# A change to a kernel

A Trainium2 kernel in raw Bass. Each change is traced through the code before it is run; then its result is given, and at the end why.

## The kernel

This version passes the check below. Parts that the changes do not touch are left out, as marked.

~~~python
import concourse.bass as bass
from concourse import mybir
from concourse.alu_op_type import AluOpType as ALU
def spend(eng, sem, n=1):
    eng.sem_inc(sem, -n)
def graph_layers(nc, at, x_rows, x_cols, t_col, b_t, w1, w1_t, b1_c, w2, bias_rows, l1_w, l2_w, l3_w,
                 ident, rank_mats, out):
    f32, f32r, bf16, u16 = mybir.dt.float32, mybir.dt.float32r, mybir.dt.bfloat16, mybir.dt.uint16
    ACT = mybir.ActivationFunctionType
    AX = mybir.AxisListType.X
    P = 128
    D = x_cols.shape[0]
    N = x_cols.shape[1]
    BLK = 1024
    NB = N // BLK
    G = N // P
    Q = BLK // P
    NQ = 4
    SUB = Q // NQ
    RING = 4
    HALF = 512
    HID = w1.shape[1]
    HC = HID // P
# ... lines 24 to 29 left out
    def place(name, shape, dt, at_byte=None):
        size = 4 if dt in (f32, f32r) else 2
        for n in shape[1:]:
            size *= n
        off = (at_off[0] + 31) // 32 * 32 if at_byte is None else at_byte
        if at_byte is None:
            at_off[0] = off + size
        return nc.alloc_sbuf_tensor_at(name, shape, dt, offset=off), off
    T, T_at = place("T", [P, 2, G, P], f32r)
    SV, SV_at = place("SV", [P, N], f32)
    O, _ = place("O", [P, G, D], f32)
# ... lines 41 to 52 stand in the diff
    comb4, _ = place("comb4", [P, D], f32)
    w02, _ = place("w02", [D, D], f32)
    l2w_sb, _ = place("l2w_sb", [D, 2 * D], f32)
    l3w_sb, _ = place("l3w_sb", [D, D], f32)
    ones_st, _ = place("ones_st", [P, P], f32r)
    zst, _ = place("zst", [P, P], bf16)
    zmv, _ = place("zmv", [P, HALF], bf16)
    rank_b, _ = place("rank_b", [P, 2, P], bf16)
    bias, _ = place("bias", [P, 4, D], f32)
    RS, _ = place("RS", [P, G], f32)
    RD, _ = place("RD", [P, G], f32)
    st1, _ = place("st1", [P, Q], f32)
# ... lines 65 to 77 stand in the diff
    Wt, _ = place("Wt", [P, 2, BLK], u16, lo_at)
    assert at_off[0] <= nc.sbuf_usable_end, at_off
    sem = nc.alloc_semaphore
    raw_ready = [sem(f"raw_ready{k}") for k in range(NQ)]
    raw_free = [sem(f"raw_free{k}") for k in range(NQ)]
    hi_ready = [sem(f"hi_ready{b}") for b in range(RING)]
    hi_free = [sem(f"hi_free{b}") for b in range(RING)]
# ... lines 85 to 92 stand in the diff
    ut_ready = sem("ut_ready")
    fin_ready = sem("fin_ready")
    fin2_ready = sem("fin2_ready")
    xo_ready, xr_pe = sem("xo_ready"), sem("xr_pe")
    v_ready = sem("v_ready")
    tp_ready = sem("tp_ready")
    tt_ready = sem("tt_ready")
    var_ready, sd_ready = sem("var_ready"), sem("sd_ready")
    dve_chain, pool_chain = sem("dve_chain"), sem("pool_chain")
# ... lines 102 to 112 stand in the diff
    r_ready = [sem(f"r_ready{k}") for k in range(2)]
    w_ready = [sem(f"w_ready{k}") for k in range(2)]
    w_free = [sem(f"w_free{k}") for k in range(2)]
    o_done, o_free = sem("o_done"), sem("o_free")
    out_ready, out_free, out_all = sem("out_ready"), sem("out_free"), sem("out_all")
    PSAB = nc.alloc_psum_tensor("PSAB", [P, 4, HALF], f32)
    PSA = PSAB[:, 0:2, :].rearrange("p h n -> p (h n)")
    PSB = PSAB[:, 2:4, :].rearrange("p h n -> p (h n)")
    PSF = nc.alloc_psum_tensor("PSF", [P, Q, P], f32)
    PST = nc.alloc_psum_tensor("PST", [P, BLK], f32)[:]
    PSF_flat = PSF[:].rearrange("p q n -> p (q n)")
    def ph(slot):
        return slice(D * slot, D * slot + D)
    def u_slot(k):
        return (k - 1) % 2
# ... lines 128 to 163 stand in the diff
                for k, q in enumerate(quarters):
                    sp.wait_ge(raw_free[k], 1)
# ... lines 166 to 178 stand in the diff
                with sp.Fori(0, NB) as o:
# ... lines 180 to 185 stand in the diff
                spend(pool, pool_chain)
            nc.gpsimd.memset(T[:, 0, :, ph(1)].bitcast(f32), 1.0)
            nc.gpsimd.memset(T[:, 1, :, ph(1)].bitcast(f32), 0.0)
            nc.gpsimd.memset(ones_st[:, ph(0)].bitcast(f32), 0.0)
            nc.gpsimd.memset(ones_st[:, ph(1)].bitcast(f32), 1.0)
            nc.gpsimd.memset(zst[:], 0.0)
            nc.gpsimd.memset(zmv[:], 0.0)
            link(nc.gpsimd.memset(pick1[:], 0.0))
            link(nc.gpsimd.memset(pick1[D:D + 1, D:D + 1], 1.0))
            pool.sem_inc(pool_const, 1)
        @block.scalar
# ... lines 197 to 221 stand in the diff
                for s in range(SUB):
                    b = (q * SUB + s) % RING
                    act.wait_ge(hi_free[b], 1)
# ... lines 225 to 238 stand in the diff
                if k == 1:
                    act.wait_ge(b_done, 1)
                    spend(act, b_done)
                    nc.scalar.copy(UT[:], PSB).then_inc(b_free, 1)
                    nc.scalar.copy(SV[v, cols], PSA[v, :]).then_inc(evac_done, 1)
                else:
                    act.wait_ge(a_done, 1)
                    spend(act, a_done)
                    nc.scalar.copy(UT[u, :], PSA[u, :]).then_inc(evac_done, 1)
                    if k < 5:
                        nc.scalar.copy(SV[v, cols], PSA[v, :]).then_inc(a_free, 1)
            def transposed(k, stage):
                if (k, stage) in ((5, 0), (5, 2), (1, 2)):
                    act.wait_ge(tp_ready, 1)
                    spend(act, tp_ready)
                    nc.scalar.copy(TT[:], PST[0:D, :]).then_inc(tt_ready, 1)
            def roots(k):
                for _ in range({1: 1, 2: 0, 3: 0, 4: 1, 5: 2}[k]):
# ... lines 257 to 269 stand in the diff
                    spend(act, v_ready)
# ... lines 271 to 298 stand in the diff
                with act.Fori(0, NB) as o:
                    for n in range(Q):
                        b = n % 2
                        act.wait_ge(r_ready[b], 1)
                        spend(act, r_ready[b])
                        act.wait_ge(w_free[b], 1)
                        spend(act, w_free[b])
                        nc.scalar.activation(Wt[:, b, :], (PSF_flat, PST)[b], ACT.Relu, scale=-128.0,
                                             bias=relu_bias[:, 0:1]).then_inc(w_ready[b], 1)
# ... lines 308 to 310 left out
                act.wait_ge(out_ready, 1)
                spend(act, out_ready)
                act.dma_start(out[bass.ds(I, 1)].rearrange("o p q d -> (o p) q d"), xr[:]).then_inc(out_all, 16)
                act.wait_ge(out_all, 16)
                act.sem_inc(out_all, -16)
                act.sem_inc(out_free, 1)
        @block.vector
        def _(dve):
            def link(ins):
                ins.then_inc(dve_chain, 1)
                dve.wait_ge(dve_chain, 1)
                spend(dve, dve_chain)
            def rows(col):
                return col.unsqueeze(2).broadcast_to([P, Q, D])
            def feats(row):
                return row.unsqueeze(1).broadcast_to([P, Q, D])
            for b in range(RING):
# ... lines 328 to 358 stand in the diff
                        b = (q * SUB + s) % RING
                        dve.wait_ge(hi_ready[b], 1)
                        spend(dve, hi_ready[b])
                        dve.wait_ge(lo_free[b], 1)
                        spend(dve, lo_free[b])
                        ins = tt(lo[:, b], raw[:, q, s], hi[:, b].bitcast(f32), ALU.subtract)
                        if s < SUB - 1:
                            ins.then_inc(lo_ready[b], 1)
                        else:
                            ins.then_inc(lo_done, 1)
                    dve.wait_ge(lo_done, 1)
                    spend(dve, lo_done)
                    dve.sem_inc(lo_ready[b], 1)
                    dve.sem_inc(raw_free[q], 1)
            def add_partial(k, I):
                u = ph(u_slot(k))
                dve.wait_ge(evac_done, 1)
                spend(dve, evac_done)
                if k == 1:
                    tt(UT[u, :], UT[u, :], PSA[u, :], ALU.add).then_inc(ut_ready, 1)
                else:
                    tt(UT[u, :], UT[u, :], SV[u, bass.ds(I * BLK, BLK)], ALU.add).then_inc(ut_ready, 1)
            def add_diagonal(k, I):
                if k > 1:
# ... lines 383 to 401 stand in the diff
                        ins.then_inc(xo_ready, 1)
                    else:
                        link(ins)
            def write_v(k, I):
# ... lines 406 to 426 stand in the diff
                    tt(O[:, g, :], O[:, g, :], f1, ALU.add)
                elif k == 3:
                    link(tt(xr[:], f0, xo[:], ALU.subtract))
                    write_v(k, I)
# ... lines 431 to 455 stand in the diff
                if k == 1:
                    link(ts(RD[:, g], RS[:, g], 1.0, 1.0, ALU.add, ALU.max))
                    nc.vector.reciprocal(RD[:, g], RD[:, g])
                    dve.wait_ge(fin2_ready, 1)
                    spend(dve, fin2_ready)
                    link(tt(O[:, g, :], xr[:], PSF[:, :, 0:D], ALU.add))
                    link(tt(O[:, g, :], O[:, g, :], feats(bias[:, 1, :]), ALU.add))
                elif k == 5:
                    s1, s2, s3 = S_ov[:, 0, g, P:P + D], S_ov[:, 0, g, P + D:2 * P], S_ov[:, 1, g, P:P + D]
                    dve.wait_ge(fin2_ready, 1)
                    spend(dve, fin2_ready)
                    link(ts(sq[:], PSF[:, :, 0:D], SCALE, None, ALU.mult))
                    link(copy(s1, sq[:]))
# ... lines 469 to 502 stand in the diff
            with dve.Fori(0, NB) as I:
                g = bass.ds(I * Q, Q)
                link(nc.vector.memset(M[:, 0, :], 0.0))
                with dve.Fori(0, NB) as o:
                    for k in range(NQ):
                        dve.wait_ge(raw_ready[k], 16)
                        spend(dve, raw_ready[k], 16)
                        for n in (k * SUB, k * SUB + 1):
# ... lines 511 to 513 left out
                            stt(M[:, new, :], raw[:, k, SUB - 1 - n % 2, :], 0.0, M[:, old, :],
                                ALU.not_equal, ALU.add).then_inc(lo_done, 1)
                            dve.wait_ge(lo_done, 1)
                            spend(dve, lo_done)
                            dve.sem_inc(m_ready[n % 2], 1)
                        dve.sem_inc(raw_free[k], 1)
# ... lines 520 to 522 left out
                spend(dve, out_free)
                link(nc.vector.tensor_reduce(
                    xr[:].rearrange("p (a b) d -> p a b d", b=2),
                    PSAB[:, :, 0:6 * D].rearrange("p a (b t d) -> p a b d t", b=2, t=3), AX, ALU.add))
# ... lines 527 to 533 stand in the diff
            def small(dst, lhs, rhs, **kw):
# ... lines 535 to 574 stand in the diff
                        n_lo = 2 * len(terms)
                        terms += [(bank, w_hi, hi), (bank, w_lo, hi)]
                        terms += [(sums_bank, ones_st[:], hi)] * (sums_bank is not None)
                        for n in range(2 * len(terms)):
                            dst, w, src = terms[n // 2]
                            cols = slice(n % 2 * HALF, (n % 2 + 1) * HALF)
# ... lines 581 to 587 stand in the diff
                                ins.then_inc(hi_free[b], 1)
            def zeros(bank, start):
                for h in range(2):
                    last = mm(bank[:, h * HALF:(h + 1) * HALF], zst[:], zmv[:], start=start, stop=not start)
                return last
            def transpose(src):
# ... lines 594 to 610 stand in the diff
                    last = small(PSF[:, :, 0:D], UT[u, :], comb4[u, :])
                else:
                    pe.wait_ge(tt_ready, 1)
                    spend(pe, tt_ready)
                    for q in range(Q):
                        mm(PSF[:, q, :], TT[:, q * P:(q + 1) * P], l2w_sb[:], start=True, stop=False)
# ... lines 617 to 660 stand in the diff
                    last.then_inc(b_done, 1)
                else:
# ... lines 663 to 672 stand in the diff
            ranks = (PSF_flat, PST)
            def rank(n):
                b, old, new = n % 2, n % 4, (n + 1) % 4
                pe.wait_ge(m_ready[b], 1)
                spend(pe, m_ready[b])
                terms = [(0, new, h) for h in range(2)] + [(1, old, h) for h in range(2)]
                for i, (m, src, h) in enumerate(terms):
                    ins = mm(ranks[b][:, h * HALF:(h + 1) * HALF], rank_b[:, m, :],
                             M[:, src, h * HALF:(h + 1) * HALF], start=i < 2, stop=i >= 2)
                    if i == 0:
                        ins.then_inc(m_free[(n - 1) % 4], 1)
                    elif i == 3:
                        ins.then_inc(r_ready[b], 1)
            def weigh(n, J):
                b = n % 2
                pe.wait_ge(w_ready[b], 1)
                spend(pe, w_ready[b])
                g = J * Q + (Q - 1 - n)
                for q in range(Q):
                    last = mm(PSAB[:, q // 2, (q % 2) * 3 * D:(q % 2 + 1) * 3 * D],
                              Wt[:, b, q * P:(q + 1) * P].bitcast(bf16), S[:, bass.ds(g, 1), :].rearrange(
                                  "p o n -> p (o n)"), start=False, stop=False)
                last.then_inc(w_free[b], 1)
            def bounds(start):
                for a in range(4):
                    last = mm(PSAB[:, a, 0:6 * D], zst[:], zmv[:, 0:6 * D], start=start, stop=not start)
                return last
            with pe.Fori(0, NB) as I:
# ... lines 701 to 713 stand in the diff
def lay_out(x, adj, L0_gnn_t, L0_gnn_B, L0_gnn_W1, L0_gnn_b1, L0_gnn_W2, L0_gnn_b2, L1_gnn_weights,
            L1_gnn_bias, L2_gnn_W, L2_gnn_b, L3_gnn_weight, L3_gnn_bias):
    import numpy as np
    P, BLK = 128, 1024
    c = np.ascontiguousarray
    x, adj = np.asarray(x), np.asarray(adj)
    N, D = x.shape
    NB, Q = N // BLK, BLK // P
    w1 = np.asarray(L0_gnn_W1)
    HID = w1.shape[1]
    later = np.tril(np.ones((P, P), np.float32), -1) - 127 * np.eye(P, dtype=np.float32)
    return {
        "at": c(adj.reshape(NB, BLK, NB, 4, Q // 4, P).transpose(0, 2, 3, 5, 4, 1)).reshape(
            NB * NB * 4, P, (Q // 4) * BLK),
        "x_rows": c(x.reshape(N // P, P, D).transpose(1, 0, 2)),
# ... lines 729 to 747 left out
def kernel(**inputs):
# ... lines 749 to 752 left out
    N, D = inputs["x"].shape
# ... lines 754 to 757 left out
~~~

## The check

Each version is built for the chip and then run in the instruction-level simulator with its race detector on. The run must end, and the outputs must be finite and agree with the reference within bounds. A version can fail by a data race, a semaphore race, a deadlock, NaN or inf, wrong values, a read of memory that it has not written, or a refusal by the build. The simulator fills memory that was never written with NaN and refuses most reads of bytes that still belong to an earlier tile.

## Change 1, to the kernel above

~~~diff
--- before.py
+++ after.py
@@ -41,12 +41,17 @@
     raw, raw_at = place("raw", [P, NQ, SUB, BLK], f32)
     hi, hi_at = place("hi", [P, RING, BLK], f32r)
     lo, lo_at = place("lo", [P, RING, BLK], f32r)
-    st, _ = place("st", [P, NQ, 2, SUB, P], f32r)
-    UT, _ = place("UT", [P, BLK], f32)
+    st, _ = place("st", [P, 2, 2, SUB, P], f32r)
+    UT, UT_at = place("UT", [P, BLK], f32)
     TT, _ = place("TT", [D, BLK], f32)
     xr, _ = place("xr", [P, Q, D], f32)
-    sq, _ = place("sq", [P, Q, D], f32)
-    xo, _ = place("xo", [P, Q, D], f32)
+    hT, hT_at = place("hT", [P, HC, BLK], f32)
+    xo, _ = place("xo", [P, Q, D], f32, hT_at + 4 * BLK)
+    sq, _ = place("sq", [P, Q, D], f32, hT_at + 4 * BLK + 4 * Q * D)
+    w1_sb, _ = place("w1_sb", [D, HID], f32)
+    w2_sb, _ = place("w2_sb", [P, HC, D], f32)
+    bt_sb, _ = place("bt_sb", [D, D], f32)
+    hb_sb, _ = place("hb_sb", [P, 3, HC], f32)
     eye, _ = place("eye", [P, P], f32)
     pick1, _ = place("pick1", [P, D + 1], f32)
     comb, _ = place("comb", [P, 2 * D], f32)
@@ -65,13 +70,8 @@
     st2, _ = place("st2", [P, Q], f32)
     st3, _ = place("st3", [P, Q], f32)
     relu_bias, _ = place("relu_bias", [P, 1], f32)
-    hT, _ = place("hT", [P, HC, BLK], f32, hi_at)
-    w1_sb, _ = place("w1_sb", [D, HID], f32, lo_at)
-    w2_sb, _ = place("w2_sb", [P, HC, D], f32, lo_at + 4 * HID)
-    bt_sb, _ = place("bt_sb", [D, D], f32, lo_at + 4 * HID + 4 * HC * D)
-    hb_sb, _ = place("hb_sb", [P, 3, HC], f32, lo_at + 4 * HID + 4 * HC * D + 4 * D)
-    l1w_sb, _ = place("l1w_sb", [P, 4, D], f32, lo_at + 8192)
-    rank_f, _ = place("rank_f", [P, 2, P], f32, hi_at + 4 * HC * BLK)
+    l1w_sb, _ = place("l1w_sb", [P, 4, D], f32, UT_at)
+    rank_f, _ = place("rank_f", [P, 2, P], f32, UT_at + 16 * D)
     S_ov, _ = place("S_ov", [P, 2, G, 2 * P], bf16, T_at)
     S, _ = place("S", [P, G, 3 * D], bf16, SV_at)
     M, _ = place("M", [P, 4, BLK], bf16, hi_at)
@@ -85,8 +85,8 @@
     lo_done = sem("lo_done")
     lo_ready = [sem(f"lo_ready{b}") for b in range(RING)]
     lo_free = [sem(f"lo_free{b}") for b in range(RING)]
-    st_ready = [sem(f"st_ready{k}") for k in range(NQ)]
-    st_free = [sem(f"st_free{k}") for k in range(NQ)]
+    st_ready = [sem(f"st_ready{k}") for k in range(2)]
+    st_free = [sem(f"st_free{k}") for k in range(2)]
     b_done, b_free = sem("b_done"), sem("b_free")
     a_done, a_free = sem("a_done"), sem("a_free")
     evac_done = sem("evac_done")
@@ -102,11 +102,10 @@
     c_hid, c_x, c_rest = sem("c_hid"), sem("c_x"), sem("c_rest")
     c_hid2, c_rest2 = sem("c_hid2"), sem("c_rest2")
     h_ready, tanh_ready = sem("h_ready"), sem("tanh_ready")
+    x_ready = sem("x_ready")
     hb_ready = sem("hb_ready")
-    pre_fin, pre_free = sem("pre_fin"), sem("pre_free")
-    const_ready = sem("const_ready")
     pool_const = sem("pool_const")
-    pre_done = sem("pre_done")
+    t_start, const_ready = sem("t_start"), sem("const_ready")
     s_copied = sem("s_copied")
     m_ready = [sem(f"m_ready{k}") for k in range(2)]
     m_free = [sem(f"m_free{k}") for k in range(4)]
@@ -128,36 +127,29 @@
     def block_of(k, r):
         return r if k % 2 else NB - 1 - r
     def sweep_rows(eng, k, row):
-        row(k, 0, None if k == 1 else (k - 1, block_of(k - 1, NB - 1)), k == 1, False)
-        last = NB - 1 if k == 1 else NB
-        if last > 1:
-            with eng.Fori(1, last) as r:
-                row(k, r, (k, block_of(k, r - 1)), k == 1, True)
+        row(k, 0, None if k == 1 else (k - 1, block_of(k - 1, NB - 1)), k == 1, False, False)
+        if k > 1 or NB > 2:
+            row(k, 1, (k, block_of(k, 0)), k == 1, False, True)
+        if NB > (3 if k == 1 else 2):
+            with eng.Fori(2, NB - 1 if k == 1 else NB) as r:
+                row(k, r, (k, block_of(k, r - 1)), k == 1, True, True)
         if k == 1:
-            row(k, NB - 1, (k, block_of(k, NB - 2)), False, True)
-    def units(eng, k, r, upper, unit):
-        if upper:
-            with eng.Fori(r + 1, NB) as J:
+            row(k, NB - 1, (k, block_of(k, NB - 2)), False, NB > 2, True)
+    def above(eng, r, unit):
+        with eng.Fori(r + 1, NB) as J:
+            unit(J)
+    def older_units(eng, k, r, unit):
+        if k % 2:
+            with eng.Fori(0, r - 1) as J:
                 unit(J)
         else:
-            with eng.Fori(0, r) as o:
-                unit(o if k % 2 else NB - 1 - o)
+            with eng.Fori(0, r - 1) as o:
+                unit(NB - 1 - o)
     with nc.Block() as block:
         @block.sync
         def _(sp):
-            for dst, src in ((w1_sb, w1), (w2_sb, w2), (bt_sb, b_t)):
-                sp.dma_start(dst[:], src).then_inc(c_hid, 16)
-            for n, src in enumerate((w1_t, b1_c, t_col)):
-                sp.dma_start(hb_sb[:, n, :], src).then_inc(c_hid2, 16)
-            sp.dma_start(SV[0:D, :], x_cols).then_inc(c_x, 16)
-            sp.dma_start(O[:], x_rows).then_inc(c_rest, 16)
-            sp.dma_start(bias[:], bias_rows).then_inc(c_rest, 16)
-            for lo_p in (0, D):
-                sp.dma_start(l1w_sb[lo_p:lo_p + D], l1_w).then_inc(c_rest, 16)
-            sp.dma_start(eye[:], ident).then_inc(c_rest, 16)
-            sp.dma_start(l2w_sb[:], l2_w).then_inc(c_rest2, 16)
-            sp.dma_start(l3w_sb[:], l3_w).then_inc(c_rest2, 16)
-            sp.dma_start(rank_f[:], rank_mats).then_inc(c_rest2, 16)
+            sp.dma_start(O[:], x_rows).then_inc(c_x, 16)
+            sp.dma_start(bias[:], bias_rows).then_inc(c_x, 16)
             for k in range(NQ):
                 sp.sem_inc(raw_free[k], 1)
             def load(I, J, quarters=range(NQ)):
@@ -166,13 +158,15 @@
                     spend(sp, raw_free[k])
                     sp.dma_start(raw[:, k], at[bass.ds((I * NB + J) * NQ + q, 1)].rearrange(
                         "o p (s i) -> (o p) s i", s=SUB)).then_inc(raw_ready[k], 16)
-            def row(k, r, prev, upper, off):
+            def row(k, r, prev, upper, older, newest):
                 I = block_of(k, r)
                 load(I, I)
                 if upper:
-                    units(sp, k, r, True, lambda J: load(I, J))
-                if off:
-                    units(sp, k, r, False, lambda J: load(I, J))
+                    above(sp, r, lambda J: load(I, J))
+                if older:
+                    older_units(sp, k, r, lambda J: load(I, J))
+                if newest:
+                    load(I, block_of(k, r - 1))
             for k in range(1, 6):
                 sweep_rows(sp, k, row)
             with sp.Fori(0, NB) as I:
@@ -180,6 +174,15 @@
                     load(I, NB - 1 - o, range(NQ - 1, -1, -1))
         @block.gpsimd
         def _(pool):
+            for n, src in enumerate((w1_t, b1_c, t_col)):
+                pool.dma_start(hb_sb[:, n, :], src).then_inc(c_hid, 16)
+            for lo_p in (0, D):
+                pool.dma_start(l1w_sb[lo_p:lo_p + D], l1_w).then_inc(c_rest, 16)
+            pool.dma_start(rank_f[:], rank_mats).then_inc(c_rest, 16)
+            pool.dma_start(eye[:], ident).then_inc(c_rest, 16)
+            for dst, src in ((w1_sb, w1), (w2_sb, w2), (bt_sb, b_t), (l2w_sb, l2_w), (l3w_sb, l3_w)):
+                pool.dma_start(dst[:], src).then_inc(c_hid2, 16)
+            pool.dma_start(SV[0:D, :], x_cols).then_inc(c_hid2, 16)
             def link(ins):
                 ins.then_inc(pool_chain, 1)
                 pool.wait_ge(pool_chain, 1)
@@ -197,25 +200,11 @@
         def _(act):
             for b in range(RING):
                 act.sem_inc(hi_free[b], 1)
-            for q in range(NQ - 1):
-                act.sem_inc(st_free[q], 1)
-            act.wait_ge(c_x, 16)
-            act.wait_ge(hb_ready, 1)
-            spend(act, hb_ready)
-            with act.Fori(0, NB) as I:
-                for c in range(HC):
-                    act.wait_ge(h_ready, 1)
-                    spend(act, h_ready)
-                    nc.scalar.activation(hT[:, c, :], (PSA, PSB)[c], ACT.Tanh,
-                                         bias=hb_sb[:, 0, c:c + 1]).then_inc(tanh_ready, 1)
-                nc.scalar.copy(TT[:], SV[0:D, bass.ds(I * BLK, BLK)]).then_inc(tt_ready, 1)
-            act.wait_ge(pre_done, 1)
-            spend(act, pre_done)
-            act.wait_ge(pool_const, 1)
+            act.sem_inc(st_free[0], 1)
             def prepare(k, J, quarters=range(NQ)):
                 for q in quarters:
-                    split_hi(q)
                     operand(k, J, q)
+                    split_hi((q + 1) % NQ)
             def split_hi(q):
                 act.wait_ge(raw_ready[q], 16)
                 spend(act, raw_ready[q], 16)
@@ -225,14 +214,23 @@
                     spend(act, hi_free[b])
                     nc.scalar.copy(hi[:, b], raw[:, q, s]).then_inc(hi_ready[b], 1)
             def operand(k, J, q):
-                act.wait_ge(st_free[q], 1)
-                spend(act, st_free[q])
+                b = q % 2
+                act.wait_ge(st_free[b], 1)
+                spend(act, st_free[b])
                 g = bass.ds(J * Q + q * SUB, SUB)
                 if k == 5:
-                    src, dst = T[:, :, g, ph(0)], st[:, q, :, :, ph(0)]
+                    src, dst = T[:, :, g, ph(0)], st[:, b, :, :, ph(0)]
                 else:
-                    src, dst = T[:, :, g, :], st[:, q]
-                nc.scalar.copy(dst, src.bitcast(f32)).then_inc(st_ready[q], 1)
+                    src, dst = T[:, :, g, :], st[:, b]
+                nc.scalar.copy(dst, src.bitcast(f32)).then_inc(st_ready[b], 1)
+            def hidden(k, I, c):
+                if k == 1:
+                    if c == 0:
+                        nc.scalar.copy(TT[:], SV[0:D, bass.ds(I * BLK, BLK)]).then_inc(x_ready, 1)
+                    act.wait_ge(h_ready, 1)
+                    spend(act, h_ready)
+                    nc.scalar.activation(hT[:, c, :], PST, ACT.Tanh, bias=hb_sb[:, 0, c:c + 1]).then_inc(
+                        tanh_ready, 1)
             def evacuate(k, I):
                 u, v = ph(u_slot(k)), ph(1 - u_slot(k))
                 cols = bass.ds(I * BLK, BLK)
@@ -257,13 +255,15 @@
                     act.wait_ge(var_ready, 1)
                     spend(act, var_ready)
                     nc.scalar.activation(st2[:], st1[:], ACT.Sqrt).then_inc(sd_ready, 1)
-            def row(k, r, prev, upper, off):
+            def row(k, r, prev, upper, older, newest):
                 I = block_of(k, r)
-                if prev and prev[0] != k:
-                    split_hi(0)
+                same = prev and prev[0] == k
+                if prev and not same:
                     split_hi(1)
                     transposed(prev[0], 0)
+                    hidden(*prev, 0)
                     evacuate(*prev)
+                    hidden(*prev, 1)
                     roots(prev[0])
                     transposed(prev[0], 2)
                     act.wait_ge(v_ready, 1)
@@ -271,28 +271,38 @@
                     operand(k, I, 0)
                     operand(k, I, 1)
                 else:
-                    prepare(k, I, (0, 1))
-                    if prev:
+                    prepare(k, I, (0,))
+                    operand(k, I, 1)
+                    if same:
                         transposed(k, 0)
+                        hidden(*prev, 0)
                         evacuate(*prev)
+                        hidden(*prev, 1)
+                split_hi(2)
                 prepare(k, I, (2, 3))
-                if prev and prev[0] == k:
+                if upper:
+                    above(act, r, lambda J: prepare(k, J))
+                if older:
+                    older_units(act, k, r, lambda J: prepare(k, J))
+                if same:
                     roots(k)
-                if upper:
-                    units(act, k, r, True, lambda J: prepare(k, J))
-                if prev and prev[0] == k and k < 5:
-                    act.wait_ge(v_ready, 1)
-                    spend(act, v_ready)
-                if off:
-                    units(act, k, r, False, lambda J: prepare(k, J))
-                if prev and prev[0] == k:
+                    if k < 5:
+                        act.wait_ge(v_ready, 1)
+                        spend(act, v_ready)
+                if newest:
+                    prepare(k, block_of(k, r - 1))
+                if same:
                     transposed(k, 2)
+            act.wait_ge(pool_const, 1)
+            act.wait_ge(t_start, 1)
+            split_hi(0)
             for k in range(1, 6):
                 sweep_rows(act, k, row)
             transposed(5, 0)
             evacuate(5, block_of(5, NB - 1))
             roots(5)
             transposed(5, 2)
+            act.sem_inc(raw_ready[0], 16)
             for b in range(2):
                 act.sem_inc(w_free[b], 1)
             with act.Fori(0, NB) as I:
@@ -328,31 +338,26 @@
                 dve.sem_inc(lo_free[b], 1)
             tt, ts = nc.vector.tensor_tensor, nc.vector.tensor_scalar
             stt, copy = nc.vector.scalar_tensor_tensor, nc.vector.tensor_copy
-            dve.wait_ge(c_hid2, 48)
+            dve.wait_ge(c_x, 32)
+            link(copy(T[:, 0, :, ph(0)], O[:]))
+            link(tt(T[:, 1, :, ph(0)], O[:], T[:, 0, :, ph(0)].bitcast(f32), ALU.subtract))
+            dve.wait_ge(c_hid, 48)
+            tt(O[:], O[:], bias[:, 0, :].unsqueeze(1).broadcast_to([P, G, D]), ALU.add)
             link(tt(hb_sb[:, 0, :], hb_sb[:, 0, :], hb_sb[:, 2, :], ALU.mult))
-            tt(hb_sb[:, 0, :], hb_sb[:, 0, :], hb_sb[:, 1, :], ALU.add).then_inc(hb_ready, 1)
-            dve.wait_ge(c_rest, 80)
-            dve.wait_ge(c_rest2, 48)
-            with dve.Fori(0, NB) as I:
-                g = bass.ds(I * Q, Q)
-                th, tl = T[:, 0, g, ph(0)], T[:, 1, g, ph(0)]
-                dve.wait_ge(pre_fin, 1)
-                spend(dve, pre_fin)
-                link(copy(th, PSF[:, :, 0:D]))
-                link(tt(O[:, g, :], O[:, g, :], PSF[:, :, D:2 * D], ALU.add))
-                link(tt(O[:, g, :], O[:, g, :], feats(bias[:, 0, :]), ALU.add))
-                tt(tl, PSF[:, :, 0:D], th.bitcast(f32), ALU.subtract).then_inc(pre_free, 1)
+            tt(hb_sb[:, 0, :], hb_sb[:, 0, :], hb_sb[:, 1, :], ALU.add).then_inc(t_start, 1)
+            dve.wait_ge(c_rest, 64)
+            dve.wait_ge(c_hid2, 96)
+            dve.wait_ge(pool_const, 1)
             a0, a1 = ph(0), ph(1)
             copy(rank_b[:], rank_f[:])
+            copy(pick1[a0, 0:D], bt_sb[:])
             tt(w02[:], l1w_sb[a0, 0, :], l1w_sb[a0, 2, :], ALU.subtract)
             copy(comb[a1, 0:D], eye[a1, D:2 * D])
-            tt(comb[a1, D:2 * D], l1w_sb[a1, 1, :], l1w_sb[a1, 3, :], ALU.subtract).then_inc(pre_done, 1)
+            tt(comb[a1, D:2 * D], l1w_sb[a1, 1, :], l1w_sb[a1, 3, :], ALU.subtract)
             ts(comb[a0, 0:D], eye[a0, 0:D], 2.0, None, ALU.mult)
             ts(comb[a0, D:2 * D], l1w_sb[a0, 2, :], 2.0, None, ALU.mult)
-            ts(comb4[a1, :], l1w_sb[a1, 3, :], 2.0, None, ALU.mult)
             nc.vector.memset(relu_bias[:], float(128 * (CUT - MARK)))
-            dve.wait_ge(pool_const, 1)
-            copy(pick1[a0, 0:D], eye[a0, 0:D]).then_inc(const_ready, 1)
+            ts(comb4[a1, :], l1w_sb[a1, 3, :], 2.0, None, ALU.mult).then_inc(const_ready, 1)
             def split_lo(quarters):
                 for q in quarters:
                     for s in range(SUB):
@@ -383,19 +388,21 @@
                     u, cols = ph(u_slot(k)), bass.ds(I * BLK, BLK)
                     dve.wait_ge(b_done, 1)
                     spend(dve, b_done)
-                    tt(SV[u, cols], SV[u, cols], PSB[u, :], ALU.add).then_inc(b_free, 1)
-            def normalise(dst, signal):
+                    link(tt(SV[u, cols], SV[u, cols], PSB[u, :], ALU.add))
+                    dve.sem_inc(b_free, 1)
+            def centre():
                 link(nc.vector.tensor_reduce(st1[:], xr[:], AX, ALU.add))
                 link(stt(xr[:], rows(st1[:]), -1.0 / D, xr[:], ALU.mult, ALU.add))
                 link(tt(sq[:], xr[:], xr[:], ALU.mult))
                 link(nc.vector.tensor_reduce(st1[:], sq[:], AX, ALU.add))
                 ts(st1[:], st1[:], 1.0 / D, EPS, ALU.mult, ALU.add).then_inc(var_ready, 1)
+            def scale():
                 dve.wait_ge(sd_ready, 1)
                 spend(dve, sd_ready)
                 link(nc.vector.reciprocal(st3[:], st2[:]))
-                tt(dst, xr[:], rows(st3[:]), ALU.mult).then_inc(signal, 1)
+                return tt(xr[:], xr[:], rows(st3[:]), ALU.mult)
             def whole(k, I):
-                if k % 2:
+                if k in (3, 5):
                     src = T[:, :, bass.ds(I * Q, Q), ph(1 if k == 3 else 0)].bitcast(f32)
                     ins = tt(xo[:], src[:, 0], src[:, 1], ALU.add)
                     if k == 5:
@@ -406,21 +413,17 @@
                 dst = T[:, :, bass.ds(I * Q, Q), ph(1 - u_slot(k))]
                 link(copy(dst[:, 0], xr[:]))
                 tt(dst[:, 1], xr[:], dst[:, 0].bitcast(f32), ALU.subtract).then_inc(v_ready, 1)
-            def finish(k, I):
+            def finish_first(k, I):
                 g = bass.ds(I * Q, Q)
                 f0, f1 = PSF[:, :, 0:D], PSF[:, :, D:2 * D]
                 dve.wait_ge(fin_ready, 1)
                 spend(dve, fin_ready)
                 if k == 1:
                     link(copy(RS[:, g], PSF[:, :, D]))
-                    link(tt(sq[:], xo[:], rows(RS[:, g]), ALU.mult))
+                    link(tt(sq[:], PST[:, 0:Q * D].rearrange("p (q d) -> p q d", q=Q), rows(RS[:, g]), ALU.mult))
                     link(tt(xr[:], f0, sq[:], ALU.subtract))
                     link(tt(xr[:], xr[:], O[:, g, :], ALU.add))
-                    normalise(xr[:], dve_chain)
-                    dve.wait_ge(dve_chain, 1)
-                    spend(dve, dve_chain)
-                    dve.sem_inc(xr_pe, 1)
-                    write_v(k, I)
+                    centre()
                 elif k == 2:
                     link(copy(xr[:], f0))
                     write_v(k, I)
@@ -431,25 +434,31 @@
                     tt(O[:, g, :], O[:, g, :], f1, ALU.add)
                 elif k == 4:
                     link(tt(xr[:], f0, O[:, g, :], ALU.add))
-                    normalise(xr[:], dve_chain)
-                    dve.wait_ge(dve_chain, 1)
-                    spend(dve, dve_chain)
-                    write_v(k, I)
+                    centre()
                 else:
                     link(tt(sq[:], f1, rows(RD[:, g]), ALU.mult))
                     link(tt(xr[:], f0, sq[:], ALU.add))
                     link(tt(xr[:], xr[:], feats(bias[:, 2, :]), ALU.add))
                     link(stt(sq[:], xr[:], 0.0, xr[:], ALU.max, ALU.mult))
                     nc.vector.tensor_reduce(st1[:], sq[:], AX, ALU.add).then_inc(var_ready, 1)
+            def finish_last(k, I):
+                g = bass.ds(I * Q, Q)
+                if k == 1:
+                    link(scale())
+                    dve.sem_inc(xr_pe, 1)
+                    write_v(k, I)
+                elif k == 4:
+                    link(scale())
+                    write_v(k, I)
+                elif k == 5:
                     dve.wait_ge(sd_ready, 1)
                     spend(dve, sd_ready)
                     link(ts(st3[:], st2[:], L2_EPS, None, ALU.max))
                     link(nc.vector.reciprocal(st3[:], st3[:]))
                     link(stt(xr[:], xr[:], 0.0, rows(st3[:]), ALU.max, ALU.mult))
                     link(tt(xr[:], xr[:], xo[:], ALU.add))
-                    normalise(xr[:], dve_chain)
-                    dve.wait_ge(dve_chain, 1)
-                    spend(dve, dve_chain)
+                    centre()
+                    link(scale())
                     copy(O[:, g, :], xr[:]).then_inc(xr_pe, 1)
             def after(k, I):
                 g = bass.ds(I * Q, Q)
@@ -469,34 +478,44 @@
                     link(tt(sq[:], sq[:], s1, ALU.subtract))
                     link(copy(s2, sq[:]))
                     link(tt(s3, sq[:], s2, ALU.subtract))
-            def row(k, r, prev, upper, off):
+            def row(k, r, prev, upper, older, newest):
+                same = prev and prev[0] == k
                 if prev:
                     whole(*prev)
                 split_lo((0, 1))
                 if prev:
                     add_partial(*prev)
-                    if prev[0] != k:
-                        finish(*prev)
-                        after(*prev)
+                if prev and not same:
+                    finish_first(*prev)
+                    finish_last(*prev)
+                    after(*prev)
                 split_lo((2, 3))
-                if prev and prev[0] == k:
-                    finish(*prev)
+                if same:
+                    finish_first(*prev)
+                if upper:
+                    above(dve, r, lambda J: split_lo(range(NQ)))
+                if older:
+                    older_units(dve, k, r, lambda J: split_lo(range(NQ)))
+                if same:
+                    finish_last(*prev)
+                if newest:
+                    split_lo(range(NQ))
+                if same:
+                    after(*prev)
                 add_diagonal(k, block_of(k, r))
-                if upper:
-                    units(dve, k, r, True, lambda J: split_lo(range(NQ)))
-                if off:
-                    units(dve, k, r, False, lambda J: split_lo(range(NQ)))
-                if prev and prev[0] == k:
-                    after(*prev)
             for k in range(1, 6):
                 sweep_rows(dve, k, row)
             last = block_of(5, NB - 1)
             whole(5, last)
             add_partial(5, last)
-            finish(5, last)
+            finish_first(5, last)
+            finish_last(5, last)
             after(5, last)
             copy(S[:, :, 0:2 * D], S_ov[:, 0, :, P:2 * P])
             copy(S[:, :, 2 * D:3 * D], S_ov[:, 1, :, P:P + D]).then_inc(s_copied, 1)
+            for b in range(SUB):
+                dve.wait_ge(hi_ready[b], 1)
+                spend(dve, hi_ready[b])
             dve.sem_inc(m_free[1], 1)
             dve.sem_inc(m_free[2], 1)
             dve.sem_inc(out_free, 1)
@@ -527,7 +546,8 @@
                 dve.sem_inc(o_free, 1)
                 link(tt(xr[:], xr[:], feats(bias[:, 3, :]), ALU.add))
                 link(tt(xr[:], xr[:], O[:, g, :], ALU.add))
-                normalise(xr[:], out_ready)
+                centre()
+                scale().then_inc(out_ready, 1)
         @block.tensor
         def _(pe):
             mm = nc.tensor.matmul
@@ -535,40 +555,18 @@
                 for q in range(Q):
                     last = mm(dst[:, q, :], lhs[:, q * P:(q + 1) * P], rhs, start=True, stop=True)
                 return last
-            pe.sem_inc(pre_free, 1)
             pe.sem_inc(b_free, 1)
             pe.sem_inc(a_free, 1)
-            pe.wait_ge(c_hid, 48)
-            pe.wait_ge(c_x, 16)
-            with pe.Fori(0, NB) as I:
-                for c in range(HC):
-                    for h in range(2):
-                        last = mm((PSA, PSB)[c][:, h * HALF:(h + 1) * HALF], w1_sb[:, c * P:(c + 1) * P],
-                                  SV[0:D, bass.ds(I * BLK + h * HALF, HALF)], start=True, stop=True)
-                    last.then_inc(h_ready, 1)
-                pe.wait_ge(tt_ready, 1)
-                spend(pe, tt_ready)
-                pe.wait_ge(tanh_ready, HC)
-                spend(pe, tanh_ready, HC)
-                pe.wait_ge(pre_free, 1)
-                spend(pe, pre_free)
-                small(PSF[:, :, 0:D], TT, bt_sb[:])
-                for q in range(Q):
-                    for c in range(HC):
-                        last = mm(PSF[:, q, D:2 * D], hT[:, c, q * P:(q + 1) * P], w2_sb[:, c, :],
-                                  start=c == 0, stop=c == HC - 1)
-                last.then_inc(pre_fin, 1)
+            pe.wait_ge(pool_const, 1)
             pe.wait_ge(const_ready, 1)
-            spend(pe, const_ready)
-            pe.wait_ge(pool_const, 1)
             def multiply(bank, quarters=range(NQ), sums_bank=None, start=False, stop=False):
                 for q in quarters:
-                    pe.wait_ge(st_ready[q], 1)
-                    spend(pe, st_ready[q])
+                    pe.wait_ge(st_ready[q % 2], 1)
+                    spend(pe, st_ready[q % 2])
                     for s in range(SUB):
                         b = (q * SUB + s) % RING
                         first, last = start and q + s == 0, stop and q == NQ - 1 and s == SUB - 1
-                        w_hi, w_lo = st[:, q, 0, s, :], st[:, q, 1, s, :]
+                        w_hi, w_lo = st[:, q % 2, 0, s, :], st[:, q % 2, 1, s, :]
                         pe.wait_ge(lo_ready[b], 1)
                         spend(pe, lo_ready[b])
                         terms = [(bank, w_hi, lo)] + [(sums_bank, ones_st[:], lo)] * (sums_bank is not None)
@@ -581,7 +579,7 @@
                             ins = mm(dst[:, cols], w, src[:, b, cols], start=first and n < 2,
                                      stop=last and n >= 2 * len(terms) - 2)
                             if n == 0 and s == 0:
-                                ins.then_inc(st_free[(q - 1) % NQ], 1)
+                                ins.then_inc(st_free[(q - 1) % 2], 1)
                             elif n == n_lo - 1:
                                 ins.then_inc(lo_free[b], 1)
                             elif n == 2 * len(terms) - 1:
@@ -594,17 +592,32 @@
                 for q in range(Q):
                     last = mm(PST[0:D, q * P:(q + 1) * P], src[:, q, :], eye[:], start=True, stop=True)
                 last.then_inc(tp_ready, 1)
-            def end0(k):
+            def hidden(k, I, c):
+                if k == 1:
+                    for h in range(2):
+                        last = mm(PST[:, h * HALF:(h + 1) * HALF], w1_sb[:, c * P:(c + 1) * P],
+                                  SV[0:D, bass.ds(I * BLK + h * HALF, HALF)], start=True, stop=True)
+                    last.then_inc(h_ready, 1)
+                    pe.wait_ge(tanh_ready, 1)
+                    spend(pe, tanh_ready)
+            def end0(k, I):
                 if k == 5:
                     pe.wait_ge(xo_ready, 1)
                     spend(pe, xo_ready)
                     transpose(xo)
-            def end1(k):
+            def end1(k, I):
                 u = ph(u_slot(k))
                 pe.wait_ge(ut_ready, 1)
                 spend(pe, ut_ready)
                 if k == 1:
-                    last = small(PSF[:, :, 0:D + 1], UT, pick1[:])
+                    pe.wait_ge(x_ready, 1)
+                    spend(pe, x_ready)
+                    for q in range(Q):
+                        cols = slice(q * P, (q + 1) * P)
+                        mm(PSF[:, q, 0:D + 1], UT[:, cols], pick1[:], start=True, stop=False)
+                        for c in range(HC):
+                            mm(PSF[:, q, 0:D], hT[:, c, cols], w2_sb[:, c, :], start=False, stop=c == HC - 1)
+                        last = mm(PST[:, q * D:(q + 1) * D], TT[:, cols], bt_sb[:], start=True, stop=True)
                 elif k < 4:
                     last = small(PSF, UT[u, :], comb[u, :])
                 elif k == 4:
@@ -617,44 +630,53 @@
                         last = mm(PSF[:, q, D:2 * D], UT[u, q * P:(q + 1) * P], l2w_sb[:, D:2 * D],
                                   start=False, stop=True)
                 last.then_inc(fin_ready, 1)
-            def end2(k):
+            def end2(k, I):
                 if k in (1, 5):
                     pe.wait_ge(xr_pe, 1)
                     spend(pe, xr_pe)
                     transpose(xr)
-            def end3(k):
+            def end3(k, I):
                 if k in (1, 5):
                     pe.wait_ge(tt_ready, 1)
                     spend(pe, tt_ready)
                     small(PSF[:, :, 0:D], TT, w02[:] if k == 1 else l3w_sb[:]).then_inc(fin2_ready, 1)
-            def row(k, r, prev, upper, off):
+            def row(k, r, prev, upper, older, newest):
                 same = prev and prev[0] == k
+                sums = PSB if k == 1 else None
                 if prev:
-                    end0(prev[0])
+                    end0(*prev)
+                    hidden(*prev, 0)
                 if prev and not same:
-                    end1(prev[0])
-                    end2(prev[0])
-                    end3(prev[0])
+                    hidden(*prev, 1)
+                    end1(*prev)
+                    end2(*prev)
+                    end3(*prev)
                 pe.wait_ge(b_free, 1)
                 spend(pe, b_free)
-                multiply(PSB, (0, 1), start=True)
+                multiply(PSB, (0,), start=True)
                 if same:
-                    end1(k)
+                    hidden(*prev, 1)
+                multiply(PSB, (1,))
+                if same:
+                    end1(*prev)
                 multiply(PSB, (2, 3), stop=k > 1)
                 if k > 1:
                     mm(PST[:, 0:2], zst[:], zmv[:, 0:2], start=True, stop=True).then_inc(b_done, 1)
                 if upper:
-                    units(pe, k, r, True, lambda J: multiply(PSB))
-                if same:
-                    end2(k)
+                    above(pe, r, lambda J: multiply(PSB))
                 if 2 <= k <= 4 or (k == 5 and not same):
                     pe.wait_ge(a_free, 1)
                     spend(pe, a_free)
                 zeros(PSA, True)
-                if off:
-                    units(pe, k, r, False, lambda J: multiply(PSA, sums_bank=PSB if k == 1 else None))
+                if older:
+                    older_units(pe, k, r, lambda J: multiply(PSA, sums_bank=sums))
+                if newest:
+                    multiply(PSA, (0, 1), sums_bank=sums)
+                    if same:
+                        end2(*prev)
+                    multiply(PSA, (2, 3), sums_bank=sums)
                 if same:
-                    end3(k)
+                    end3(*prev)
                 last = zeros(PSA, False)
                 if k == 1:
                     last = zeros(PSB, False)
@@ -663,10 +685,11 @@
                     last.then_inc(a_done, 1)
             for k in range(1, 6):
                 sweep_rows(pe, k, row)
-            end0(5)
-            end1(5)
-            end2(5)
-            end3(5)
+            last = block_of(5, NB - 1)
+            end0(5, last)
+            end1(5, last)
+            end2(5, last)
+            end3(5, last)
             pe.wait_ge(s_copied, 1)
             spend(pe, s_copied)
             pe.sem_inc(o_free, 1)
@@ -701,13 +724,17 @@
                 pe.wait_ge(o_free, 1)
                 spend(pe, o_free)
                 bounds(True)
-                with pe.Fori(0, NB) as o:
-                    J = NB - 1 - o
+                rank(0)
+                for n in range(1, Q):
+                    rank(n)
+                    weigh(n - 1, NB - 1)
+                with pe.Fori(1, NB) as o:
                     rank(0)
+                    weigh(Q - 1, NB - o)
                     for n in range(1, Q):
                         rank(n)
-                        weigh(n - 1, J)
-                    weigh(Q - 1, J)
+                        weigh(n - 1, NB - 1 - o)
+                weigh(Q - 1, 0)
                 bounds(False).then_inc(o_done, 1)
 _INS = ["at", "x_rows", "x_cols", "t_col", "b_t", "w1", "w1_t", "b1_c", "w2", "bias_rows", "l1_w", "l2_w",
         "l3_w", "ident", "rank_mats"]
~~~

### Trace

1. Inventory, in diff order.
   - Placement: `st` shrinks to two buffers. `hT` gets its own bytes, with `xo` and `sq` over its second half. `w1_sb`, `w2_sb`, `bt_sb`, `hb_sb` get own space. `l1w_sb` and `rank_f` lie over `UT`.
   - Semaphores: `st_ready` and `st_free` shrink to 2. `x_ready` and `t_start` are added; `pre_fin`, `pre_free`, `pre_done` go.
   - `sweep_rows`: arguments `older`, `newest`; `above` and `older_units` replace `units`.
   - SP and Pool: constant loads are divided between two queues.
   - ACT: prologue loop removed, `split_hi` runs one quarter ahead, `operand` uses `b = q % 2`, `hidden` added, row reordered.
   - DVE: new prologue, `finish` cut in two, `after` moved, two extra `hi_ready` waits.
   - PE: prologue loop removed, `hidden` in PST, new k=1 `end1`, row reordered, rank loop pipelined.

2. Placement. `st` falls from 8192 to 4096 bytes; with HC = 2, `hT` adds 8192 and takes in the 4096 bytes of `xo` and `sq`. Net growth is small beside the space. `xo` and `sq` need 2048 bytes each with D = 64 and Q = 8, which fills `hT[:, 1]` exactly. `l1w_sb` is 1024 bytes and `rank_f` 1024, within UT's 4096.

3. Could UT be overwritten while DVE still reads `l1w_sb`? The first UT write is ACT's copy after `b_done`. PE issues nothing towards it before `pe.wait_ge(const_ready, 1)`, and that increment sits on DVE's last constant instruction. The Trainium skill's PSUM page describes the VectorE queue as strict FIFO. That closes the overlay.

4. Startup counts. `c_x` takes two DMAs, 32. `c_hid` takes three, 48. `c_rest` takes 2 + 1 + 1, 64. `c_hid2` takes five plus `x_cols`, 96. All match the DVE waits. `hb_sb[:, 0]` is finished before `t_start`, for which ACT waits. SV's load reaches PE through `const_ready`, and ACT's first read of SV follows work released by PE.

5. The `hT` overlay in use. DVE writes `sq` for k=1 only after `fin_ready`, which follows PE's reads of `hT[:, 1]`. ACT's next tanh into that half follows `var_ready`, which follows the reads of `sq`. `whole` no longer writes `xo` for k=1. No overlap appears here.

6. Operand ring, the new count. ACT starts with `act.sem_inc(st_free[0], 1)`, so the values are free0 = 1, free1 = 0. PE releases with `ins.then_inc(st_free[(q - 1) % 2], 1)` on the first matmul of quarter q. Quarters 0 and 2 raise free1; quarters 1 and 3 raise free0. Hence ACT's operand number n, for n of at least 1, needs the first matmul of quarter number n - 1.

7. Row (1, 0) by hand, taking NB = 4 as an illustration.
   - ACT takes the branch without `prev`: operand 0 spends free0. Then `operand(k, I, 1)` waits for free1.
   - PE holds the initial `b_free`, begins quarter 0 and raises free1. Operand 1 proceeds.
   - The diagonal and three upper blocks give 16 quarters. free1 is raised 8 times and spent 8 times. free0 has 1 + 8 and spends 8.
   - At the end free0 = 1, free1 = 0. This row completes, and PE raises its end-of-row signals.

8. Row (1, 1) on ACT. `prev` is (1, block 0), so `same` holds and the else branch runs in this order:
   - `prepare(k, I, (0,))`: operand 0 spends free0, leaving 0; `split_hi(1)` follows.
   - `operand(k, I, 1)`: b = 1, `act.wait_ge(st_free[b], 1)` with free1 = 0.
   - only afterwards `hidden(*prev, 0)`, `evacuate(*prev)` and `hidden(*prev, 1)`.
   Question: can PE raise free1 before ACT gets past this wait?

9. Row (1, 1) on PE. `end0` does nothing for k=1. `hidden(*prev, 0)` issues two matmuls into PST, raises `h_ready`, and then runs `pe.wait_ge(tanh_ready, 1)`. That increment comes only from the Tanh activation in ACT's `hidden`, placed behind ACT's operand 1. The previous value is 0, since row (1, 0) has no `prev` and ran no `hidden`. PE therefore stops before `multiply(PSB, (0,), start=True)`, whose first matmul would be the only next source of free1.

10. Is there a second source of either token? The printed `st_free` increments are the single ACT seed and the matmul line. The q=2 increment of row (1, 0)'s last block was already spent by that block's operand 3. The printed `tanh_ready` increment has one site. So ACT waits on `st_free[1]`, PE waits on `tanh_ready`, and each token is behind the other's wait.

11. A second edge closes the same cycle. PE's `pe.wait_ge(b_free, 1)` also precedes quarter 0. The seed was spent in row (1, 0), and for k=1 the release is `nc.scalar.copy(UT[:], PSB).then_inc(b_free, 1)` in `evacuate`, again behind operand 1. The old layout had four `st` buffers, so operand 1 was released by quarter 2 of the preceding block, and `prepare(k, I, (0, 1))` ahead of `evacuate` could complete.

12. Other rows. For k > 1 in the same sweep, `b_free` comes from DVE's `add_diagonal` after `b_done`, with no ACT step, and `hidden` is empty. For k = 2 to 4 quarter 0 can start. At a sweep change ACT issues operands 0 and 1 after `evacuate`. The cycle is particular to k=1.

13. A later place: row (2, 0). ACT runs `split_hi(1)` and then copies SV into TT in `hidden(1, ..., 0)`. Its last wait is `hi_free[3]`, raised by quarter 3 of the newest block, while PE's `end3` reads TT after that quarter. No printed wait orders this TT rewrite after those reads, so a data race is possible there. Execution does not get that far.

14. The PE `end1` for k=1 accumulates `hT` products onto the pick1 result within each q before the next start in the bank. The rank tail shifts weigh by one; `weigh(Q - 1, NB - o)` for o = 1 gives NB - 1, and the last is block 0. These are consistent.

15. Forecast: the stop in row (1, 1) is certain on every schedule and comes ahead of the possible TT race. ACT is expected to stand at `st_free[1]` and PE at `tanh_ready`, with the other engines starving behind them.

Verdict before the run: it deadlocks (chance of passing: 3 in 100).

### Result

The version deadlocked.

~~~text
DeadlockException: Deadlock detected!
simulate(): machine quiescent with 5 timeline(s) still parked — deadlock:
  Core 0: PE waits for ACT, ACT waits for PE.
  The program has branches, so an instruction said to be still to come may never run.
  Core 0: PE is stuck at I-7246 (EventSemaphore, just after kernel.py:598): tanh_ready (Sem152) is 0 and must be >= 1. ACT I-1424 (Activation, kernel.py:232) would add 1, but comes 4 instructions after I-1419, where ACT is stuck; 7 more instructions would add to it.
  Core 0: ACT is stuck at I-1419 (EventSemaphore, just before kernel.py:225): st_free1 (Sem128) is 0 and must be >= 1. PE I-7253 (Matmult, kernel.py:579) would add 1, but comes 4 instructions after I-7246, where PE is stuck; 67 more instructions would add to it.
  Core 0: PL is stuck at I-10961 (EventSemaphore): barrier_Pool_Activation_PE_DVE_SP_gather (Sem96) is 0 and must be >= 4. ACT I-10952 (Drain) would add 1, but comes 1270 instructions after I-1419, where ACT is stuck; 3 more instructions would add to it.
  Core 0: SP is stuck at I-192 (EventSemaphore, just before kernel.py:159): raw_free2 (Sem106) is 0 and must be >= 1. DVE I-4088 (EventSemaphore, just before kernel.py:369) would add 1, but comes 10 instructions after I-4073, where DVE is stuck; 34 more instructions would add to it.
  Core 0: DVE is stuck at I-4073 (EventSemaphore, just before kernel.py:383): evac_done (Sem133) is 0 and must be >= 1. ACT I-1428 (TensorCopy, kernel.py:241) would add 1, but comes 7 instructions after I-1419, where ACT is stuck; 15 more instructions would add to it.
~~~

## Trying a fix

Steps 8 to 11 found it: ACT I-1419 wants `st_free1` from PE I-7253, PE I-7246 wants `tanh_ready` from ACT I-1424. Operand 1 must follow `evacuate`. Step 13's TT rewrite, then exposed in k=1 rows too, must follow the `h_ready` wait.

~~~diff
--- before.py
+++ after.py
@@ -226,8 +226,8 @@
             def hidden(k, I, c):
                 if k == 1:
+                    act.wait_ge(h_ready, 1)
+                    spend(act, h_ready)
                     if c == 0:
                         nc.scalar.copy(TT[:], SV[0:D, bass.ds(I * BLK, BLK)]).then_inc(x_ready, 1)
-                    act.wait_ge(h_ready, 1)
-                    spend(act, h_ready)
                     nc.scalar.activation(hT[:, c, :], PST, ACT.Tanh, bias=hb_sb[:, 0, c:c + 1]).then_inc(
                         tanh_ready, 1)
@@ -273,9 +273,10 @@
                 else:
                     prepare(k, I, (0,))
-                    operand(k, I, 1)
                     if same:
                         transposed(k, 0)
                         hidden(*prev, 0)
                         evacuate(*prev)
+                    operand(k, I, 1)
+                    if same:
                         hidden(*prev, 1)
                 split_hi(2)
~~~

The first tanh and `b_free` now precede operand 1, so PE reaches quarter 0 and raises `st_free1`; the second `hidden` follows on both engines. The `h_ready` wait puts the TT copy behind PE's `end3` reads. No count or space total changes. The remaining risk is a later fault in the reordered rows, the `hT` overlay or the rank tail, hidden so far by the early stop; none was found in the printed lines. Chance of passing: 85 in 100.

The patched version passed the check.

The run confirms that the two moves together pass the check; it is a simulator result, as the patched version was not run on a chip. The cycle is cured, and the change is kept apart from the order of those two steps on ACT. The move of TT's copy was not tested alone. Given up: for k > 1, where step 12 found no cycle, operand 1 can no longer run ahead of `evacuate`; for k=1, TT's copy no longer overlaps the `hidden` matmuls.

## Why change 1 failed

The rule comes from the code: with two `st` buffers, operand 1 needs quarter 0 of its own block, so nothing that PE needs before quarter 0 may stand behind it on ACT. Four buffers gave that slot back at quarter 2 of the preceding block, which protected the old order. A chip would hang too; the Trainium skill's page "Debugging Trainium Hangs" names an unsatisfiable set of semaphore waits as a cause.

The trace in hindsight. The forecast of the deadlock was right, by the real cause. Steps 8 and 9 decided it, and step 11 found the `b_free` edge that the message does not print.

Step 12 is false in "with no ACT step": `add_diagonal` follows `add_partial`, whose `evac_done` wait is met by ACT's `evacuate`, and `finish_last`, whose `sd_ready` wait for k = 4 and 5 is met by an ACT Sqrt. ACT issues both before the next row's operand 1, so no cycle follows.

The result settles the first stop. It does not settle step 13's TT race, which the failing version never reached. In the patched version the TT copy comes after the wait for `h_ready`, which PE raises after the previous row's `end3`, so that order holds there. Step 2 gives no source for HC = 2; it fits the old `(PSA, PSB)[c]`, but the width itself is not printed.

To carry over. When a change shrinks a ring of operand buffers, recount which consumer step releases each slot, and check that the producer's wait for it does not stand before work that the consumer needs to reach that step, in every kind of row.
